# A change to a kernel

A Trainium2 kernel in raw Bass. Each change is traced through the code before it is run; then its result is given, and at the end why.

## The inputs

From the reference program:

~~~python
kernel_name = 'mk_recurrent_d1_jaxref_r4_cca3bb'
_drawn_inputs = setup_inputs
def setup_inputs(seed: int=0):
    np.random.seed(seed)
    _w = jnp.asarray
    def _L0_attn_setup():
        import jax, jax.numpy as jnp
        import numpy as np
        BATCH, SEQ, D_MODEL, N_HEADS, D_HEAD = (2, 512, 512, 16, 128)
        ATTN_SCALE = np.sqrt(D_HEAD).astype(np.float32)
        IGNORE = jnp.float32(-100000.0)
        key = jax.random.key(seed)
        ks = jax.random.split(key, 5)
        init = 1.0 / np.sqrt(D_MODEL)
        return {'x': jax.random.normal(ks[0], (BATCH, SEQ, D_MODEL), jnp.float32), 'W_Q': jax.random.normal(ks[1], (N_HEADS, D_MODEL, D_HEAD), jnp.float32) * init, 'W_K': jax.random.normal(ks[2], (N_HEADS, D_MODEL, D_HEAD), jnp.float32) * init, 'W_V': jax.random.normal(ks[3], (N_HEADS, D_MODEL, D_HEAD), jnp.float32) * init, 'W_O': jax.random.normal(ks[4], (N_HEADS, D_HEAD, D_MODEL), jnp.float32) * init, 'b_Q': jnp.zeros((N_HEADS, D_HEAD), jnp.float32), 'b_K': jnp.zeros((N_HEADS, D_HEAD), jnp.float32), 'b_V': jnp.zeros((N_HEADS, D_HEAD), jnp.float32), 'b_O': jnp.zeros((D_MODEL,), jnp.float32)}
    _L0_attn_in = _L0_attn_setup()
    def _L0_ffn_setup():
        import jax, jax.numpy as jnp
        import numpy as np
        HIDDEN = 512
        INTER = 1408
        B, S = (2, 512)
        def _ternary(key, shape):
            return jax.random.randint(key, shape, -1, 2).astype(jnp.float32)
        key = jax.random.key(seed)
        ks = jax.random.split(key, 7)
        x = jax.random.normal(ks[0], (B, S, HIDDEN), dtype=jnp.float32)
        gate_w = _ternary(ks[1], (INTER, HIDDEN))
        up_w = _ternary(ks[2], (INTER, HIDDEN))
        down_w = _ternary(ks[3], (HIDDEN, INTER))
        gate_s = jax.random.uniform(ks[4], (INTER,), minval=0.01, maxval=0.1, dtype=jnp.float32)
        up_s = jax.random.uniform(ks[5], (INTER,), minval=0.01, maxval=0.1, dtype=jnp.float32)
        down_s = jax.random.uniform(ks[6], (HIDDEN,), minval=0.01, maxval=0.1, dtype=jnp.float32)
        return {'x': x, 'gate_w': gate_w, 'up_w': up_w, 'down_w': down_w, 'gate_s': gate_s, 'up_s': up_s, 'down_s': down_s}
    _L0_ffn_in = _L0_ffn_setup()
    _d = {'L0_attn_x': _L0_attn_in['x'], 'L0_attn_W_Q': _L0_attn_in['W_Q'], 'L0_attn_W_K': _L0_attn_in['W_K'], 'L0_attn_W_V': _L0_attn_in['W_V'], 'L0_attn_W_O': _L0_attn_in['W_O'], 'L0_attn_b_Q': _L0_attn_in['b_Q'], 'L0_attn_b_K': _L0_attn_in['b_K'], 'L0_attn_b_V': _L0_attn_in['b_V'], 'L0_attn_b_O': _L0_attn_in['b_O'], 'L0_ffn_gate_w': _L0_ffn_in['gate_w'], 'L0_ffn_up_w': _L0_ffn_in['up_w'], 'L0_ffn_down_w': _L0_ffn_in['down_w'], 'L0_ffn_gate_s': _L0_ffn_in['gate_s'], 'L0_ffn_up_s': _L0_ffn_in['up_s'], 'L0_ffn_down_s': _L0_ffn_in['down_s']}
    _x0 = _d['L0_attn_x']
    _d['L0_attn_x'] = jax.random.normal(jax.random.fold_in(jax.random.key(seed), 1), (4, 512, 512), dtype=_x0.dtype)
    del _x0
    return _d
def setup_inputs(seed=0):
    import zlib
    import numpy as np
    out = dict(_drawn_inputs(seed))
    spreads = {'L0_attn_b_Q': (0.0, 0.315),
     'L0_attn_b_K': (0.0, 0.8),
     'L0_attn_b_V': (0.0, 0.1),
     'L0_attn_b_O': (0.0, 0.1)}
    factors = {}
    for name, (base, spread) in spreads.items():
        noise = np.random.default_rng([zlib.crc32(name.encode()), seed]).standard_normal(out[name].shape)
        drawn = base * np.exp(spread * noise) if base else spread * noise
        out[name] = jnp.asarray(drawn.astype(out[name].dtype))
    for name, factor in factors.items():
        out[name] = (out[name] * factor).astype(out[name].dtype)
    return out
~~~

## The kernel

This version passes the check below. Parts that the changes do not touch are left out, as marked.

~~~python
from contextlib import ExitStack
import concourse.bass as bass
from concourse import mybir
ALU = mybir.AluOpType
ACT = mybir.ActivationFunctionType
AX_X = mybir.AxisListType.X
F32 = mybir.dt.float32
F16 = mybir.dt.float16
ds = bass.ds
P = 128
B, S, D = 4, 512, 512
T = B * S
H, E = 16, 128
F = 1408
KT = D // P
TT = S // P
MT = F // P
HG = 4
NU = B * H
TAIL = T // P - TT
TAIL_ADDED = (H // HG - 1) * (T // P)
TAIL_HOMES = 6
POOL_TILES = 10
# ... lines 24 to 27 left out
HALF = S // 2
GROUPS = H // HG
SLOTS = 16
FFN_SLOTS = 29
SPLITS = 25
SUMS = 12
SLOT_SPLITS = [(0, (0,)), (0, (1,)), (0, (2, 3)), (0, (4,)), (0, (5, 6)),
# ... lines 35 to 39 left out
SLOT_LOADS = {3: (0, 1), 4: (3, 2), 8: (0, 1), 9: (3, 2), 12: (0, 1), 13: (3, 2), 14: (0, 1), 15: (2, 3)}
LAG = 5
UNIT_SLOTS = FFN_SLOTS - LAG
# ... lines 43 to 49 stand in the diff
TAIL_PAIRS = V_PAIRS - T // P // 2
SPLIT_OF = [0, 2, 3, 0, 1, 3, 2]
ROW_TURNS = 16 * 2
FB = 3
WS = 16.0
SCORE_SCALE = float(E) ** -0.5 / WS ** 2
# ... lines 56 to 58 left out
SCORE_TILES = [(3, 0, 0, 0), (2, 1, 0, 512), (0, 1, 384, 896), (1, 2, 0, 1024)]
P_AT = {i: at for i, _, _, at in SCORE_TILES}
# ... lines 61 to 67 left out
FIRST_CHECKED = 2
PASSES = ((0, 0), (0, 1), (1, 0))
EXACT_STATIONARY = ((0, 0), (0, 1))
EXACT_MOVING = ((0, 0), (1, 0))
def build(nc, x, ffn_w, attn_w, cols, b_o, down_s, out):
    x_chunks = x.rearrange("(c t p) d -> c p t d", t=TT, p=P)
    x_tiles = x.rearrange("(t p) d -> t p d", p=P)
    out_tiles = out.rearrange("(t p) d -> t p d", p=P)
# ... lines 76 to 81 left out
    with ExitStack() as ctx:
        def sb(name, shape, dt):
            return ctx.enter_context(nc.sbuf_tensor(name, shape, dt))
        def sem(name):
            return ctx.enter_context(nc.semaphore(name))
# ... lines 87 to 92 left out
        x_in, at = carve(at, TT * D, F32)
# ... lines 94 to 98 left out
        x_in = x_in.rearrange("p (t d) -> p t d", t=TT)
        HT = [ht.rearrange("p (a s n) -> p a s n", a=2, s=3)[:, part] for part in (0, 1)]
# ... lines 101 to 112 left out
        acc, at = carve(53248 - 2 * (T // P) * D, (T // P) * D, F32)
        WO = wo.rearrange("p (k s n) -> p k s n", k=HG, s=2)
# ... lines 115 to 128 left out
        acc = acc.rearrange("p (t d) -> p t d", d=D)
# ... lines 130 to 143 left out
        silu_last, x_last = slots(xt_all, 0), slots(st_all, 0)
# ... lines 145 to 156 left out
        Q = [sb(f"Q_{n}", [P, S], F16) for n in ("hi", "lo")]
        K = [sb(f"K_{n}", [P, S], F16) for n in ("hi", "lo")]
# ... lines 159 to 165 left out
        b_o_rows = sb("b_o_rows", [P, D], F32)
        down_rows = sb("down_rows", [P, D], F32)
        W_OUT = [w_out[:, 0:1024], w_out[:, 1024:2048], down_rows[:].bitcast(F16), b_o_rows[:].bitcast(F16)]
# ... lines 169 to 186 left out
        bank = [ctx.enter_context(nc.psum_tensor(f"bank{i}", [P, 512], F32)) for i in range(8)]
        GATE, UP, XB, DOWN = bank[0], bank[1], bank[2:4], bank[4:8]
        QB, KB, VB, OB = bank[2], bank[3], bank[1], bank[7]
        SC, ZB = [bank[0], bank[4], bank[5]], bank[6]
        LAST = [QB, KB, OB, VB]
        LAST_Z = [bank[4], bank[5]]
        def out_bank(t):
            return VB if t in (57, 59) else OB
        V_BANKS = {0: (SC[0], SC[1])}
        def v_banks(p):
            return V_BANKS.get(p, (VB, SC[2]))
        def xt_bank(k):
# ... lines 199 to 205 left out
        x_loaded = [sem(f"x_loaded{i}") for i in range(TT)]
# ... lines 207 to 237 left out
        park_done = sem("park_done")
# ... lines 239 to 252 left out
        p4_mm = sem("p4_mm")
# ... lines 254 to 257 left out
        p7_ok = sem("p7_ok")
# ... lines 259 to 261 left out
        k_lo = sem("k_lo")
# ... lines 263 to 268 left out
        out_added = sem("out_added")
# ... lines 270 to 276 left out
        gaps_ok = sem("gaps_ok")
        transposing = sem("transposing")
        pt_ok = [sem("pt_hi_ok"), sem("pt_lo_ok")]
# ... lines 280 to 286 stand in the diff
        end_add = sem("end_add")
        base_mul = sem("base_mul")
        base_ok = sem("base_ok")
        last_mm = sem("last_mm")
        last_mul = sem("last_mul")
        pool_sum = sem("pool_sum")
        last_sum = sem("last_sum")
        last_stored = sem("last_stored")
# ... lines 295 to 299 left out
        def split_rows_out(g, j, e, part):
            rows = W_OUT[OUT_OF[nth_split(g, j, e)]]
            if j < 2:
                return rows.rearrange("p (h s n) -> p h s n", h=HG, s=2)[:, :, part, :]
# ... lines 304 to 312 left out
        def split_to(g, j, e):
            if j < 2:
                return qk_w[g * HG:(g + 1) * HG, :, e, j, :].rearrange("h p n -> p h n")
            return v_w[g, :, V_ORDER.index(e)] if j == 2 else o_w[g, :, e]
        def split_from(g, j, e):
            rows = W_OUT[OUT_OF[nth_split(g, j, e)]]
            return rows.rearrange("p (h n) -> p h n", h=HG) if j < 2 else rows
        def halves(tile, half):
            return tile[:, half * HALF:(half + 1) * HALF]
        def head_of(u):
            return (u // (T // P)) * HG + u % HG
        def bias_of(kind, u):
            return biases[:, ds(head_of(u) + kind * H, 1)]
        def last_z_part(part, half):
            u = NU - 1
            return Z[part][:, (u // HG) % 2, u % HG, half * 2 * P:(half + 1) * 2 * P]
        block = ctx.enter_context(nc.Block())
        @block.sync
        def _(sp):
            def load_x(c):
                for t in range(TT):
                    sp.dma_start(x_in[:, t], x_tiles[TT * c + t]).then_inc(x_loaded[t], 16)
            def load_ffn(m):
# ... lines 336 to 342 stand in the diff
            load_ffn(2)
            sp.dma_start(down_rows[:], down_s.partition_broadcast(P)).then_inc(const_loaded, 16)
            sp.dma_start(b_o_rows[:], b_o.partition_broadcast(P)).then_inc(const_loaded, 16)
# ... lines 346 to 348 left out
            load_x(1)
            for m in range(5, MT):
                load_ffn(m)
            def turn_rows(j, to, c, load=None):
                for part, split in ((0, xs_hi), (1, xs_lo)):
                    sp.wait_ge(split, TT * (j + 1))
                    if part == 1 and load is not None:
                        load_x(load)
                    sp.dma_start_transpose(out=to[part][:, c].rearrange("p t k q -> p (t k) q"),
# ... lines 358 to 361 left out
            def store_w(g, j, e):
                n = nth_split(g, j, e)
                sp.wait_ge(w_lo, n + 1)
                sp.dma_start(split_to(g, j, e), split_from(g, j, e)).then_inc(w_stored[OUT_OF[n]], 16)
# ... lines 366 to 377 left out
            def wait_stored(splits):
                for b in range(4):
                    if b in OUT_OF[:splits]:
                        sp.wait_ge(w_stored[b], 16 * OUT_OF[:splits].count(b))
# ... lines 382 to 411 left out
            def load_qk(u):
                wait_stored(nth_split(u // (T // P), 2, 0))
# ... lines 414 to 447 left out
            for u in range(NU):
# ... lines 449 to 451 left out
                if u % (T // P) == LAG and u > LAG:
                    sp.wait_ge(out_mm, u - LAG)
                    load_wo(u // (T // P))
                if (u + 3) % (T // P) == 0 and u + 3 < NU:
                    load_wv((u + 3) // (T // P), 2)
                if LAG < u <= LAST_SLOT_UNIT + 1:
                    weight_traffic(UNIT_SLOTS + u - 1)
# ... lines 459 to 461 left out
                if (u + 4) % (T // P) == 0 and u + 4 < NU:
                    load_wv((u + 4) // (T // P), 1)
                if (u + 5) % (T // P) == 0 and u + 5 < NU:
                    load_wv((u + 5) // (T // P), 0)
# ... lines 466 to 475 stand in the diff
            nc.gpsimd.memset(mask[:], 0.0).then_inc(blank_ok, 1)
            nc.gpsimd.memset(minus_half[:], -0.5).then_inc(blank_ok, 1)
            nc.gpsimd.memset(ones[:], 1.0).then_inc(ident_ok, 1)
# ... lines 479 to 481 left out
            nc.gpsimd.affine_select(out=mask[:, S - P:], in_=mask[:, S - P:], compare_op=ALU.is_ge, fill=MASKED, base=0,
                                    pattern=[[-1, P]], channel_multiplier=1).then_inc(ident_ok, 1)
            pool.wait_ge(const_loaded, 48)
            nc.gpsimd.tensor_scalar(ffn_scales[:], cols_in[:, 3 * H:], 1.0 / WS, None, ALU.mult).then_inc(const_scaled, 1)
            nc.gpsimd.tensor_scalar(biases[:], cols_in[:, 0:3 * H], WS, None, ALU.mult).then_inc(const_scaled, 1)
            nc.gpsimd.tensor_scalar(down_rows[:], down_rows[:], 1.0 / WS, None, ALU.mult).then_inc(const_scaled, 1)
            for c in range(1, B + 1):
# ... lines 489 to 491 left out
                if c > 1:
                    first = 0 if c == B else 1
                    pool.wait_ge(rstd_step, 3 * min(c, B - 1) + 4)
                    for t in (2, 3):
                        pool.wait_ge(x_loaded[t], 16 * (c + 1))
                        nc.gpsimd.tensor_scalar(x_in[:, t], x_in[:, t], moments_all[:, first, t, 0:1], rstd_all[:, first, t:t + 1],
                                                ALU.subtract, ALU.mult).then_inc(xn_pool_ok, 1)
            pool.wait_ge(score_mm, 1)
# ... lines 500 to 508 stand in the diff
                g, i = divmod(slot, SLOTS)
                j, splits = SLOT_SPLITS[i]
# ... lines 511 to 514 left out
            def sum_weights(slot):
                g, i = divmod(slot, SLOTS)
                j, _ = SLOT_SPLITS[i]
                for nth in SLOT_SUMS.get(i, ()):
                    to, a, b = ((0, 1, 0), (1, 3, 1), (3, 3, 0), (2, 2, 3))[nth]
# ... lines 520 to 526 left out
                    nc.gpsimd.tensor_tensor(w_in[:, to], w_in[:, a], w_in[:, b], ALU.subtract).then_inc(w_sum, 1)
            for u in range(LAG - 1, LAST_SLOT_UNIT + 1):
                keys_done(u)
                if u >= LAG:
# ... lines 531 to 533 left out
            def load_last(t):
                pool.dma_start(x_last[:, t], x_tiles[TAIL + t]).then_inc(last_loaded[t], 16)
                pool.dma_start(silu_last[:, t], parked_tiles[TAIL + t]).then_inc(last_loaded[t], 16)
            def load_tail(t):
                if t >= TAIL_HOMES:
                    pool.wait_ge(stored[t % TAIL_HOMES], 16)
                pool.dma_start(x_again(t), x_tiles[t]).then_inc(tail_loaded[t % TAIL_HOMES], 16)
# ... lines 541 to 544 left out
            def base(t):
                pool.wait_ge(out_added, TAIL_ADDED)
                pool.wait_ge(last_loaded[t], 32)
                nc.gpsimd.tensor_tensor(acc[:, TAIL + t], acc[:, TAIL + t], silu_last[:, t], ALU.mult).then_inc(base_mul, 1)
                pool.wait_ge(base_mul, t + 1)
                nc.gpsimd.tensor_tensor(acc[:, TAIL + t], acc[:, TAIL + t], x_last[:, t], ALU.add).then_inc(base_ok, 1)
            def finish(t):
                pool.wait_ge(tail_loaded[t % TAIL_HOMES], 32 * (t // TAIL_HOMES + 1))
                pool.wait_ge(out_added, TAIL_ADDED + t + 1)
                nc.gpsimd.tensor_tensor(silu_again(t), acc[:, t], silu_again(t), ALU.mult).then_inc(tail_mul, 1)
                pool.wait_ge(tail_mul, t + 1)
                nc.gpsimd.tensor_tensor(silu_again(t), silu_again(t), x_again(t), ALU.add).then_inc(tail_add, 1)
                pool.wait_ge(tail_add, t + 1)
                pool.dma_start(out_tiles[t], silu_again(t)).then_inc(stored[t % TAIL_HOMES], 16)
# ... lines 559 to 583 left out
            for t in (0, 1):
                pool.wait_ge(last_mul, t + 1)
                nc.gpsimd.tensor_tensor(silu_last[:, t], silu_last[:, t], acc[:, TAIL + t],
                                        ALU.add).then_inc(pool_sum, 1)
            for i in range(TAIL_HOMES):
                pool.wait_ge(stored[i], 16 * len(range(i, POOL_TILES, TAIL_HOMES)))
        @block.tensor
        def _(pe):
            def product(out, stationary, moving, tiles, first=True, last=True, passes=PASSES, partial=False):
                for n, k in enumerate(tiles):
                    for i, (a, b) in enumerate(passes):
                        mm = nc.tensor.matmul(out, stationary(a, k), moving(b, k),
                                              start=first and n == 0 and i == 0,
                                              stop=last and n == len(tiles) - 1 and i == len(passes) - 1,
                                              skip_group_check=partial)
                return mm
# ... lines 600 to 609 left out
            def down(c, m, slot, tiles, start, stop, exact):
                for t in tiles:
                    if start and not (isinstance(c, int) and c == 0):
                        pe.wait_ge(down_scaled, TT * (c - 1) + t + 1)
                    mm = product(DOWN[t][:], lambda a, _: HT[a][:, slot, t * P:(t + 1) * P],
                                 lambda b, _: FW[b][:, m, 2, :], [0], start, stop,
                                 EXACT_MOVING if exact else PASSES)
                    if stop:
                        mm.then_inc(down_mm, 1)
            def step(c, m, slot, before, exact, split_weights=False, before_up=None, after_up=None):
                n = MT * c + m
                first, final = (isinstance(before[1], int) and before[1] == v for v in (0, MT - 1))
# ... lines 622 to 673 left out
            for k in range(KT):
                pe.wait_ge(xt_lo, k + 1)
                mm = project_ffn(GATE, 0, 0, 0, False, [k], k == 0, k == KT - 1)
            mm.then_inc(gate_mm, 1)
            pe.wait_ge(fw_lo, 2)
            project_ffn(UP, 1, 0, 0, False).then_inc(up_mm, 1)
            def check(m):
                pe.wait_ge(lo_summed, m)
                first = isinstance(m, int) and m == FIRST_CHECKED
# ... lines 683 to 697 left out
            with pe.Fori(1, (MT - 1) // 2) as i:
                for par in range(2):
                    checked_step(2 * i + par, par)
            PRODUCTS = {1: (B11, XT, 0, 0, QB, True), 2: (B21, XT, 2, 0, KB, True), 3: (B22, ST, 2, 0, QB, False),
                        4: (T4, XT, 2, 1, KB, False), 5: (T1, ST, 2, 1, QB, False), 6: (T2, ST, 0, 0, QB, False),
                        7: (T3, ST, 0, 1, KB, True)}
            def head_product(n, name, signal):
                combo, rows, k0, half, to, first = PRODUCTS[name]
                product(to[:, 0:HALF], lambda a, k: QKW[:, n % 2, combo, k, a, :],
                        lambda b, k: rows[b][:, (n // HG) % B, 2 * half:2 * half + 2, k0 + k, :],
                        range(2), first, True, partial=True).then_inc(signal, 1)
            def v_product(p, name):
                combo, rows, k0, half, to, first = PRODUCTS[name]
# ... lines 711 to 721 stand in the diff
                if n > 0:
# ... lines 723 to 731 stand in the diff
                        score_tile(g, ((1, 0),), False, False)
# ... lines 733 to 739 stand in the diff
                if v_sums:
                    pe.wait_ge(v_sum, v_sums)
                score_tile(3)
            def weigh_v(u):
                def part(a, b, j, first=False, last=False):
                    return nc.tensor.matmul(ZB[:, j * P:], V[a][:, (u // HG) % 2, j, ds((u % HG) * E, E)],
                                            PT[b][:, (J_STEP + 1) * j:J_STEP * j + TT, :].rearrange("p i q -> p (i q)"),
                                            start=first, stop=last)
                pe.wait_ge(pt_ok[0], 16 * (u + 1))
                for j in range(TT):
                    part(0, 0, j, first=j == 0)
                    part(1, 0, j)
                pe.wait_ge(pt_ok[1], 16 * (u + 1))
                for j in range(TT):
                    mm = part(0, 1, j, last=j == TT - 1)
                mm.then_inc(z_mm, 1)
            def weigh_last_v():
# ... lines 757 to 759 left out
                for half in (0, 1):
                    keys = range(2 * (half + 1))
                    for j in keys:
                        i0 = max(j, 2 * half)
                        mm = product(LAST_Z[half][:, (i0 - 2 * half) * P:2 * P],
                                     lambda a, _: V[a][:, (u // HG) % 2, j, ds((u % HG) * E, E)],
# ... lines 766 to 774 stand in the diff
                loads = p // (V_PAIRS // GROUPS) + 1
                pe.wait_ge(qk_loaded, 16 * (n + 1))
                pe.wait_ge(q_lo, 2 * n)
                pe.wait_ge(k_lo, 2 * n)
                if u > 0:
                    head_product(n, 1, p1_mm)
                    head_product(n, 2, p2_mm)
# ... lines 782 to 790 left out
                head_product(n, 6, p6_mm)
                pe.wait_ge(sum_ok, 3 * n + 1)
                head_product(n, 7, p7_mm)
                if v:
                    pe.wait_ge(exp_ok, 2 * n)
                    v_product(p, 2 if opens else 7)
                else:
# ... lines 798 to 811 stand in the diff
                    pe.wait_ge(v_copied, 3 * p + 1)
                    v_product(p, 6)
                elif v:
                    pe.wait_ge(v_sum, 3 * p + 2)
                    v_product(p, 3)
                if out:
                    project_out_tile(u - LAG, (1, 2, 3))
                if u == NU - 2:
                    project_out_tile(u - LAG + 1)
# ... lines 821 to 826 left out
            def project_out_tile(t, heads=range(HG)):
                if heads[0] == 0:
                    if isinstance(t, int) and t == 0:
                        pe.wait_ge(down_scaled, TT * B)
                    else:
                        pe.wait_ge(out_added, t - 1 if t >= 57 else t)
                    pe.wait_ge(wo_loaded, 16 * (t // (T // P) + 1))
                mm = project_out(out_bank(t)[:], t, heads, heads[0] == 0, heads[-1] == HG - 1)
                if heads[-1] == HG - 1:
                    mm.then_inc(out_mm, 1)
# ... lines 837 to 849 left out
            pe.wait_ge(p7_ok, 1)
# ... lines 851 to 871 left out
            pe.wait_ge(k_lo, 2)
            head_product(1, 1, p1_mm)
            head_product(1, 2, p2_mm)
# ... lines 875 to 882 left out
            for t in range(TT - 1):
                if t >= 2:
                    pe.wait_ge(out_added, 57 + t)
                project_out(LAST[t][:], 60 + t, range(2), last=False)
            pe.wait_ge(z_lo, NU - 1)
            for t in range(TT - 1):
                project_out(LAST[t][:], 60 + t, [2], first=False, last=False)
            pe.wait_ge(exp_ok, 2 * NU)
            weigh_last_v()
            for half in (0, 1):
                pe.wait_ge(z_lo, NU + half)
# ... lines 894 to 901 stand in the diff
                act.wait_ge(ffn_loaded[m % FB], 16 * (m // FB + 1))
                for w in range(3):
                    nc.scalar.activation(FW[0][:, m, w, :], FFN_IN[m % FB][:, w], ACT.Copy, scale=WS).then_inc(fw_hi, 1)
# ... lines 905 to 910 left out
            def scale_weights(slot):
                g, i = divmod(slot, SLOTS)
                j, _ = SLOT_SPLITS[i]
                for b in SLOT_SCALES.get(i, ()):
                    act.wait_ge(w_loaded[b], 16 * (4 * g + j + 1))
                    nc.scalar.activation(w_in[:, b], w_in[:, b], ACT.Copy, scale=WS).then_inc(w_scaled, 1)
            def split_weights(slot):
                g, i = divmod(slot, SLOTS)
                j, splits = SLOT_SPLITS[i]
                for e in splits:
                    n = nth_split(g, j, e)
                    if j < 3 and e >= 3:
                        act.wait_ge(w_sum, SUMS * g + 4 * j + e - 2)
                    else:
                        act.wait_ge(w_scaled, 4 * (4 * g + j) + (SPLIT_OF[e] if j < 3 else e) + 1)
# ... lines 926 to 932 stand in the diff
                nc.scalar.activation(std[:], var_eps[:], ACT.Sqrt).then_inc(std_ok, 1)
            def split_x(k):
                act.wait_ge(xt_mm, k + 1)
                nc.scalar.activation(XT[0][:, 0, :, k, :], xt_rows(k), ACT.Copy).then_inc(xt_hi, 1)
            def split_rows(j, tiles):
                if j > 0 and tiles[0] == (2 if j == 2 * (B - 1) else 0):
                    act.wait_ge(rows_turned, ROW_TURNS * j)
                for t in tiles:
# ... lines 941 to 950 left out
                    nc.scalar.activation(XS[0][:, t], x_in[:, t], ACT.Copy).then_inc(xs_hi, 1)
# ... lines 952 to 955 left out
            def park(c):
                act.wait_ge(down_silu, TT * (c + 1))
                act.dma_start(parked_chunks[c], ffn_out).then_inc(park_done, 16)
# ... lines 959 to 969 left out
            def store_weights(slot):
                g, i = divmod(slot, SLOTS)
                j, splits = SLOT_SPLITS[i]
                for e in splits:
                    n = nth_split(g, j, e)
                    act.wait_ge(w_lo, n + 1)
                    act.dma_start(split_to(g, j, e), split_from(g, j, e)).then_inc(w_stored[OUT_OF[n]], 16)
            def later_step(c, m):
# ... lines 978 to 991 left out
                    split_rows(2 * c - 1, (0, 1) if m == 1 else (2, 3))
                if m == 7 and c < B - 1:
# ... lines 994 to 999 stand in the diff
            split_ffn(0)
            for k in range(KT):
# ... lines 1002 to 1021 left out
            def first_query_hi(n):
                act.wait_ge(sum_ok, 3 * n + 1)
                nc.scalar.activation(halves(Q[0], 0), sums[:, 0], ACT.Copy).then_inc(q_hi, 1)
            def copy_p1(n):
                act.wait_ge(p1_mm, n + 1)
                nc.scalar.activation(sums[:, 0], halves(QB, 0), ACT.Identity, bias=bias_of(0, n)).then_inc(s1_ok, 1)
            def copy_u2_p7(n):
                act.wait_ge(p6_mm, n + 1)
                nc.scalar.activation(sums[:, 1], halves(QB, 0), ACT.Identity, bias=bias_of(0, n)).then_inc(u2_ok, 1)
                act.wait_ge(p7_mm, n + 1)
                nc.scalar.activation(sums[:, 2], halves(KB, 0), ACT.Identity, bias=bias_of(1, n)).then_inc(p7_ok, 1)
            def second_key_hi(n):
                act.wait_ge(sum_ok, 3 * n + 2)
                nc.scalar.activation(halves(K[0], 1), sums[:, 2], ACT.Copy).then_inc(k_hi, 1)
            def second_query_hi(n):
                act.wait_ge(sum_ok, 3 * n + 3)
                nc.scalar.activation(halves(Q[0], 1), sums[:, 1], ACT.Copy).then_inc(q_hi, 1)
            def first_key_hi(n):
                act.wait_ge(p3_mm, n + 1)
                nc.scalar.activation(halves(K[0], 0), halves(QB, 0), ACT.Identity, bias=bias_of(1, n)).then_inc(k_hi, 1)
            def v_rows(p, half):
                return V[0][:, (p // 2) % 2, p % 2 + 2 * half, :]
            def copy_v(p, i):
                name = (1, 6, 7)[i]
                act.wait_ge(vp_mm[name], p + 1)
                if p > 1 and i > 0:
                    act.wait_ge(v_lo, 3 * p)
                nc.scalar.activation(v_parts(p)[:, i], v_banks(p)[0 if i < 2 else 1][:, 0:HALF], ACT.Copy).then_inc(v_copied, 1)
            def first_v_hi(p):
                act.wait_ge(v_sum, p + 1 if p < 2 else 3 * p + 1)
                nc.scalar.activation(halves(v_rows(p, 0), 0), v_parts(p)[:, 0], ACT.Copy).then_inc(v_hi, 1)
            def second_v_hi(p):
                act.wait_ge(vp_mm[3], p + 1)
                nc.scalar.activation(halves(v_rows(p, 0), 1), v_banks(p)[0][:, 0:HALF], ACT.Copy).then_inc(v_hi, 1)
# ... lines 1056 to 1058 left out
            def exps(n):
                for g, (i, b_, col, at) in enumerate(SCORE_TILES):
                    width = (i + 1) * P
                    if g != 2:
                        act.wait_ge(maxed, TT * n + EXP_AFTER[g])
                    e = nc.scalar.activation(probs[:, at:at + width], SC[b_][:, col:col + width], ACT.Exp,
# ... lines 1065 to 1068 left out
            def split_probs(n, groups):
                if groups[0] == 0 and not (isinstance(n, int) and n == 0):
                    act.wait_ge(pt_ok[0], 16 * n)
                for g in groups:
                    i, _, _, at = SCORE_TILES[g]
                    if i >= TT - 2:
                        act.wait_ge(inverted, 2 * n + TT - i)
                    nc.scalar.activation(query_blocks(0, i), probs_by_block(i, at), ACT.Copy,
                                         scale=inv_sum[:, i:i + 1]).then_inc(p_hi, 1)
            def split_z(u):
                act.wait_ge(z_mm, u + 1)
                nc.scalar.activation(Z[0][:, (u // HG) % 2, u % HG, :], ZB[:], ACT.Identity,
                                     bias=bias_of(2, u)).then_inc(z_hi, 1)
            def unit(u, weights):
                n, p = u + 1, (u + 3) // 2
                v, opens = p < V_PAIRS, u % 2 == 1
                if u > 0:
# ... lines 1086 to 1096 stand in the diff
                    split_weights(weights)
                second_key_hi(n)
                second_query_hi(n)
# ... lines 1100 to 1102 left out
                if v and opens:
                    first_v_hi(p)
                    copy_v(p, 1)
# ... lines 1106 to 1115 left out
            copy_v(0, 0)
            copy_v(1, 0)
# ... lines 1118 to 1141 left out
        def _(dve):
# ... lines 1143 to 1159 left out
            def sum_weights(slot):
                g, i = divmod(slot, SLOTS)
                j, _ = SLOT_SPLITS[i]
                for nth in SLOT_SUMS.get(i, ()):
                    to, a, b = ((0, 1, 0), (1, 3, 1), (3, 3, 0), (2, 2, 3))[nth]
# ... lines 1165 to 1171 left out
                    nc.vector.tensor_tensor(w_in[:, to], w_in[:, a], w_in[:, b], ALU.subtract).then_inc(w_sum, 1)
            def kept(c):
                first = 0 if c in (0, B) else 1
                return moments_all[:, first], rstd_all[:, first]
            def token_stats(c, tiles):
                for t in tiles:
                    dve.wait_ge(x_loaded[t], 16 * (c + 1))
                    nc.vector.bn_stats(out=stats[:, t], in_=x_in[:, t]).then_inc(stats_ok, 1)
            def variances(c):
                moments, _ = kept(c)
# ... lines 1182 to 1185 left out
                nc.vector.tensor_scalar(var_eps[:], moments[:, :, 1], EPS, None, ALU.add).then_inc(var_ok, 1)
            def scale_x(c, tiles):
# ... lines 1188 to 1190 left out
                for t in tiles:
                    if c == B:
                        dve.wait_ge(x_loaded[t], 16 * (B + 1))
                    nc.vector.tensor_scalar(x_in[:, t], x_in[:, t], moments[:, t, 0:1], rstd[:, t:t + 1],
                                            ALU.subtract, ALU.mult).then_inc(xn_ok, 1)
            def invert_std(c):
# ... lines 1197 to 1202 left out
                nc.vector.tensor_tensor(newton_a[:], rstd0[:], rstd0[:], ALU.mult).then_inc(rstd_step, 1)
                dve.wait_ge(rstd_step, done + 1)
                nc.vector.scalar_tensor_tensor(out=newton_b[:], in0=newton_a[:], scalar=-0.5, in1=var_eps[:],
                                               op0=ALU.mult, op1=ALU.mult).then_inc(rstd_step, 1)
                dve.wait_ge(rstd_step, done + 2)
                nc.vector.scalar_tensor_tensor(out=kept(c)[1], in0=newton_b[:], scalar=1.5, in1=rstd0[:],
                                               op0=ALU.add, op1=ALU.mult).then_inc(rstd_step, 1)
# ... lines 1210 to 1214 left out
            def split_rows(j, tiles):
                for t in tiles:
                    dve.wait_ge(xs_hi, TT * j + (t + 2) % TT + 1 if j == 2 * (B - 1) else TT * j + t + 1)
                    nc.vector.tensor_tensor(XS[1][:, t], x_in[:, t], XS[0][:, t], ALU.subtract).then_inc(xs_lo, 1)
            def combine_rows(nth, second):
                a11, a12 = x_in[:, 0:2, 0:HALF], x_in[:, 0:2, HALF:D]
                a21, a22 = x_in[:, 2:4, 0:HALF], x_in[:, 2:4, HALF:D]
                if not second:
# ... lines 1223 to 1227 left out
                    nc.vector.tensor_tensor(a22, a21, a22, ALU.add).then_inc(s_ok, 1)
# ... lines 1229 to 1234 left out
            def scale_down(c, tiles):
                for t in tiles:
                    dve.wait_ge(down_mm, TT * c + t + 1)
                    if t == 0 and not (isinstance(c, int) and c == 0):
                        dve.wait_ge(park_done, 16 * c)
                    nc.vector.tensor_tensor(ffn_out[:, t], DOWN[t][:], down_rows[:], ALU.mult).then_inc(down_scaled, 1)
            def step(c, m, slot, down_of=None, amid=None):
# ... lines 1242 to 1246 left out
                nc.vector.scalar_tensor_tensor(out=hidden, in0=UP[:], scalar=ffn_scales[:, ds(MT + m, 1)],
                                               in1=silu_gate, op0=ALU.mult, op1=ALU.mult).then_inc(hidden_ok, 1)
# ... lines 1249 to 1293 left out
            def check(m):
                n = m - FIRST_CHECKED
                dve.wait_ge(lo_mm, n + 1)
                if n == 0:
                    nc.vector.tensor_reduce(lo_total[:], XB[0][0:1, 0:m + 1], AX_X, ALU.add).then_inc(lo_known, 1)
                else:
                    nc.vector.tensor_tensor(lo_total[:], XB[0][0:1, 0:1], lo_total[:], ALU.add).then_inc(lo_known, 1)
# ... lines 1301 to 1327 left out
            def first_query_sum(n):
                dve.wait_ge(s1_ok, n + 1)
                dve.wait_ge(p2_mm, n + 1)
                nc.vector.tensor_tensor(sums[:, 0], halves(KB, 0), sums[:, 0], ALU.add).then_inc(sum_ok, 1)
            def second_key_sum(n):
                dve.wait_ge(p7_ok, n + 1)
                dve.wait_ge(p5_mm, n + 1)
                nc.vector.tensor_tensor(sums[:, 2], halves(QB, 0), sums[:, 2], ALU.add).then_inc(sum_ok, 1)
            def second_query_sum(n):
                dve.wait_ge(u2_ok, n + 1)
                dve.wait_ge(p4_mm, n + 1)
                nc.vector.tensor_tensor(sums[:, 1], halves(KB, 0), sums[:, 1], ALU.add).then_inc(sum_ok, 1)
            def first_query_lo(n):
                dve.wait_ge(q_hi, 2 * n + 1)
                nc.vector.tensor_tensor(halves(Q[1], 0), sums[:, 0], halves(Q[0], 0), ALU.subtract).then_inc(q_lo, 1)
            def second_key_lo(n):
                dve.wait_ge(k_hi, 2 * n + 1)
                nc.vector.tensor_tensor(halves(K[1], 1), sums[:, 2], halves(K[0], 1), ALU.subtract).then_inc(k_lo, 1)
            def second_query_lo(n):
                dve.wait_ge(q_hi, 2 * n + 2)
                nc.vector.tensor_tensor(halves(Q[1], 1), sums[:, 1], halves(Q[0], 1), ALU.subtract).then_inc(q_lo, 1)
            def first_key_lo(n):
                dve.wait_ge(k_hi, 2 * n + 2)
                nc.vector.scalar_tensor_tensor(out=halves(K[1], 0), in0=halves(QB, 0), scalar=bias_of(1, n),
                                               in1=halves(K[0], 0), op0=ALU.add, op1=ALU.subtract).then_inc(k_lo, 1)
            def sum_v(p, i):
# ... lines 1354 to 1356 left out
                nc.vector.tensor_tensor(v_parts(p)[:, part], v_banks(p)[bank_][:, 0:HALF], v_parts(p)[:, part],
                                        ALU.add).then_inc(v_sum, 1)
# ... lines 1359 to 1372 left out
            def maxima(n):
                for g, (i, b_, col, _) in enumerate(SCORE_TILES):
                    width = (i + 1) * P
# ... lines 1376 to 1378 left out
                    nc.vector.tensor_tensor_reduce(
                        out=SC[b_][:, col:col + width], in0=SC[b_][:, col:col + width], in1=mask[:, S - width:],
                        scale=-SCORE_SCALE, scalar=NO_MIN, op0=ALU.add, op1=ALU.min,
                        accum_out=neg_max[:, i:i + 1]).then_inc(maxed, 1)
            def invert_sums(n, half):
                cols_ = (slice(TT - 1, TT), slice(0, TT - 1))[half]
                dve.wait_ge(exp_ok, 2 * n + half + 1)
                nc.vector.reciprocal(inv_sum[:, cols_], row_sum[:, cols_]).then_inc(inverted, 1)
            def split_probs(n, groups):
                if groups[0] == 0 and not (isinstance(n, int) and n == 0):
                    dve.wait_ge(pt_ok[1], 16 * n)
                for g in groups:
                    i, _, _, at = SCORE_TILES[g]
                    dve.wait_ge(p_hi, TT * n + g + 1)
                    nc.vector.scalar_tensor_tensor(out=query_blocks(1, i), in0=probs_by_block(i, at),
                                                   scalar=inv_sum[:, i:i + 1], in1=query_blocks(0, i),
                                                   op0=ALU.mult, op1=ALU.subtract).then_inc(p_lo, 1)
            def split_z(u):
                dve.wait_ge(z_hi, u + 1)
                at = (u // HG) % 2
                nc.vector.scalar_tensor_tensor(out=Z[1][:, at, u % HG, :], in0=ZB[:], scalar=bias_of(2, u),
                                               in1=Z[0][:, at, u % HG, :], op0=ALU.add,
                                               op1=ALU.subtract).then_inc(z_lo, 1)
# ... lines 1402 to 1408 stand in the diff
                v, opens = p < V_PAIRS, u % 2 == 1
# ... lines 1410 to 1417 stand in the diff
                    sum_v(p, 0 if opens else 1)
                second_key_lo(n)
                second_query_sum(n)
# ... lines 1421 to 1435 left out
                if u >= LAG:
                    add_out(u - LAG)
# ... lines 1438 to 1440 left out
            second_key_sum(0)
# ... lines 1442 to 1454 left out
            first_query_sum(1)
            dve.wait_ge(ident_ok, 3)
            maxima(0)
# ... lines 1458 to 1464 stand in the diff
            add_out(58)
            split_z(62)
            add_out(59)
            for t in range(POOL_TILES, TAIL):
                dve.wait_ge(tail_loaded[t % TAIL_HOMES], 32 * (t // TAIL_HOMES + 1))
                dve.wait_ge(out_added, TAIL_ADDED + t + 1)
                nc.vector.tensor_tensor(silu_again(t), acc[:, t], silu_again(t), ALU.mult).then_inc(end_mul, 1)
                dve.wait_ge(end_mul, t - POOL_TILES + 1)
                nc.vector.tensor_tensor(silu_again(t), silu_again(t), x_again(t), ALU.add).then_inc(end_add, 1)
            for half in (0, 1):
                dve.wait_ge(z_hi, NU + half)
# ... lines 1476 to 1491 stand in the diff
    import concourse.bacc as bacc
    from concourse.bass_utils import run_bass_kernel_spmd
    x = np.ascontiguousarray(L0_attn_x).reshape(T, D)
    def up_like(w):
        return np.asarray(w).reshape(MT, P, KT, P).transpose(0, 3, 2, 1).reshape(MT, P, 1, 512)
    down = np.asarray(L0_ffn_down_w).T.reshape(MT, P, 1, D)
    ffn_w = np.ascontiguousarray(np.concatenate([up_like(L0_ffn_gate_w), up_like(L0_ffn_up_w), down], axis=2))
    def by_feature(w):
        return np.asarray(w).reshape(H // HG, HG, KT, P, E).transpose(0, 2, 3, 1, 4).reshape(H // HG, KT, P, HG * E)
    w_o = np.asarray(L0_attn_W_O).reshape(H // HG, HG, E, D)
    w_v, w_q, w_k = (by_feature(w) for w in (L0_attn_W_V, L0_attn_W_Q, L0_attn_W_K))
    def macros(g):
        for k in (0, 1):
            yield from (w_q[g, k], w_k[g, k], w_q[g, 2 + k], w_k[g, 2 + k])
        for k in (0, 2):
            for half in (slice(0, 256), slice(256, 512)):
                yield np.concatenate([w_v[g, k][:, half], w_v[g, k + 1][:, half]], axis=1)
        yield from w_o[g]
    attn_w = np.ascontiguousarray(np.stack([w for g in range(H // HG) for w in macros(g)]))
    cols = np.ascontiguousarray(np.concatenate(
        [np.asarray(b).T for b in (L0_attn_b_Q, L0_attn_b_K, L0_attn_b_V)]
# ... lines 1513 to 1521 left out
~~~

## The check

Each version is built for the chip and then run in the instruction-level simulator with its race detector on. The run must end, and the outputs must be finite and agree with the reference within bounds. A version can fail by a data race, a semaphore race, a deadlock, NaN or inf, wrong values, a read of memory that it has not written, or a refusal by the build. The simulator fills memory that was never written with NaN and refuses most reads of bytes that still belong to an earlier tile.

## Change 1, to the kernel above

~~~diff
--- before.py
+++ after.py
@@ -43,7 +43,10 @@
 LAST_SLOT_UNIT = SLOTS * GROUPS - 1 - UNIT_SLOTS
 SPLIT_ORDER = [(g, j, e) for g in range(GROUPS) for j in range(4) for e in range(7 if j < 3 else 4)]
 FFN_SPLITS = sum(len(SLOT_SPLITS[i % SLOTS][1]) for i in range(FFN_SLOTS))
-OUT_OF = [n % 2 if n < FFN_SPLITS else (n - FFN_SPLITS) % 4 for n in range(len(SPLIT_ORDER))]
+ROWS_FREE_SLOT = UNIT_SLOTS + T // P + LAG + 1
+THREE_ROWS = sum(len(SLOT_SPLITS[i % SLOTS][1]) for i in range(ROWS_FREE_SLOT))
+OUT_OF = [n % 2 if n < FFN_SPLITS else (n - FFN_SPLITS) % 3 if n < THREE_ROWS else (n - THREE_ROWS) % 4
+          for n in range(len(SPLIT_ORDER))]
 B11, B21, B22, T1, T3, T2, T4 = range(7)
 V_ORDER = [B11, B21, T2, T3, T1, T4, B22]
 V_PAIRS = T // P // 2 * (H // HG)
@@ -280,7 +283,6 @@
         z_mm = sem("z_mm")
         z_hi = sem("z_hi")
         z_lo = sem("z_lo")
-        acc_ready = sem("acc_ready")
         tail_loaded = [sem(f"tail_loaded{i}") for i in range(TAIL_HOMES)]
         last_loaded = [sem(f"last_loaded{i}") for i in range(TT)]
         end_mul = sem("end_mul")
@@ -336,7 +338,8 @@
                 if m >= FB:
                     sp.wait_ge(fw_lo, 3 * (m - FB + 1))
                 sp.dma_start(FFN_IN[m % FB], ffn_w[m]).then_inc(ffn_loaded[m % FB], 16)
-            load_x(0)
+            for t in (0, 1):
+                sp.dma_start(x_in[:, t], x_tiles[t]).then_inc(x_loaded[t], 16)
             load_ffn(0)
             sp.dma_start(cols_in[:], cols).then_inc(const_loaded, 16)
             load_ffn(1)
@@ -466,10 +469,13 @@
             for t in range(POOL_TILES, TAIL):
                 sp.wait_ge(end_add, t - POOL_TILES + 1)
                 sp.dma_start(out_tiles[t], silu_again(t)).then_inc(last_stored, 16)
-            for t in range(TT):
+            for t in range(TT - 1):
                 sp.wait_ge(pool_sum if t < 2 else last_sum, t % 2 + 1)
                 sp.dma_start(out_tiles[TAIL + t], silu_last[:, t]).then_inc(last_stored, 16)
-            sp.wait_ge(last_stored, 16 * (TT + TAIL - POOL_TILES))
+            for side in (0, 1):
+                sp.wait_ge(last_sum, 2 + side)
+                sp.dma_start(halves(out_tiles[T // P - 1], side), halves(silu_last[:, TT - 1], side)).then_inc(last_stored, 16)
+            sp.wait_ge(last_stored, 16 * (TT + 1 + TAIL - POOL_TILES))
         @block.gpsimd
         def _(pool):
             nc.gpsimd.memset(ident[:], 0.0).then_inc(blank_ok, 1)
@@ -500,9 +506,6 @@
             for part in (0, 1):
                 for at, blocks in GAPS:
                     nc.gpsimd.memset(P_SPLIT[part][:, at:at + blocks, :], 0.0).then_inc(gaps_ok, 1)
-            pool.wait_ge(park_done, 16 * B)
-            with pool.Fori(0, T // P) as t:
-                nc.gpsimd.tensor_copy(acc[:, t], b_o_rows[:]).then_inc(acc_ready, 1)
             def keys_done(u):
                 pool.wait_ge(k_lo, 2 * (u + 2))
             def split_weights(slot):
@@ -711,11 +714,11 @@
                 out = v_banks(p)[0 if to is QB else 1]
                 product(out[:, 0:HALF], lambda a, k: rows[a][:, (p // 2) % B, p % 2 + 2 * half, k0 + k, :],
                         lambda b, k: WV[combo][:, k, b, :], range(2), first, True, partial=True).then_inc(vp_mm[name], 1)
-            def score_tile(g, passes=PASSES, first=True, last=True):
+            def score_tile(g, passes=PASSES, first=True, last=True, lo=0, hi=S):
                 i, b_, col, _ = SCORE_TILES[g]
-                width = (i + 1) * P
-                mm = product(SC[b_][:, col:col + width], lambda a, _: Q[a][:, i * P:(i + 1) * P],
-                             lambda b, _: K[b][:, 0:width], [0], first, last, passes)
+                hi = min(hi, (i + 1) * P)
+                mm = product(SC[b_][:, col + lo:col + hi], lambda a, _: Q[a][:, i * P:(i + 1) * P],
+                             lambda b, _: K[b][:, lo:hi], [0], first, last, passes, partial=not (first and last))
                 if last and i != 2:
                     mm.then_inc(score_mm, 1)
             def scores(n, keys_hi_first=False, v_sums=0):
@@ -723,9 +726,12 @@
                     pe.wait_ge(exp_ok, 2 * n)
                 if keys_hi_first:
                     pe.wait_ge(q_hi, 2 * (n + 1))
+                    pe.wait_ge(k_lo, 2 * n + 1)
+                    for g in (0, 1):
+                        score_tile(g, ((0, 0), (0, 1)), True, False, lo=HALF)
                     pe.wait_ge(k_hi, 2 * (n + 1))
                     for g in (0, 1):
-                        score_tile(g, ((0, 0),), True, False)
+                        score_tile(g, ((0, 0),), True, False, hi=HALF)
                 pe.wait_ge(q_lo, 2 * (n + 1))
                 if keys_hi_first:
                     for g in (0, 1):
@@ -733,7 +739,7 @@
                 pe.wait_ge(k_lo, 2 * (n + 1))
                 for g in (0, 1):
                     if keys_hi_first:
-                        score_tile(g, ((0, 1),), False, True)
+                        score_tile(g, ((0, 1),), False, True, hi=HALF)
                     else:
                         score_tile(g)
                 score_tile(2)
@@ -766,9 +772,10 @@
                                      lambda b, _: PT[b][:, J_STEP * j + i0:J_STEP * j + 2 * half + 2, :]
                                      .rearrange("p i q -> p (i q)"), [0], j == 0, j == keys[-1])
                     mm.then_inc(z_mm, 1)
-            def project_out(to, t, heads=range(HG), first=True, last=True):
+            def project_out(to, t, heads=range(HG), first=True, last=True, side=None):
+                cols_ = slice(0, D) if side is None else slice(side * HALF, (side + 1) * HALF)
                 return product(to, lambda a, j: Z[a][:, (t // TT) % 2, j, ds((t % TT) * P, P)],
-                               lambda b, j: WO[:, j, b, :], heads, first, last)
+                               lambda b, j: WO[:, j, b, cols_], heads, first, last, partial=side is not None)
             def unit(u):
                 n, p = u + 1, (u + 3) // 2
                 v, opens, out = p < V_PAIRS, u % 2 == 1, u >= LAG
@@ -798,14 +805,18 @@
                     project_out_tile(u - LAG, (0,))
                 pe.wait_ge(u2_ok, n + 1)
                 head_product(n, 5, p5_mm)
+                if u == 0:
+                    pe.wait_ge(p7_ok, n + 1)
+                    head_product(n, 4, p4_mm)
                 if v and not opens:
                     pe.wait_ge(wv_loaded[2], 48 * loads)
                     pe.wait_ge(v_copied, 3 * p + 3)
                     v_product(p, 4)
                 if v and out:
                     project_out_tile(u - LAG, (0,))
-                pe.wait_ge(p7_ok, n + 1)
-                head_product(n, 4, p4_mm)
+                if u > 0:
+                    pe.wait_ge(p7_ok, n + 1)
+                    head_product(n, 4, p4_mm)
                 pe.wait_ge(sum_ok, 3 * n + 2)
                 head_product(n, 3, p3_mm)
                 if v and opens:
@@ -894,8 +905,10 @@
                 for t in (2 * half, 2 * half + 1):
                     if t == TT - 1:
                         pe.wait_ge(out_added, 57 + t)
-                    project_out(LAST[t][:], 60 + t, range(HG) if t == TT - 1 else [HG - 1],
-                                first=t == TT - 1).then_inc(last_mm, 1)
+                        for side in (0, 1):
+                            project_out(halves(LAST[t], side), 60 + t, range(HG), side=side).then_inc(last_mm, 1)
+                    else:
+                        project_out(LAST[t][:], 60 + t, [HG - 1], first=False).then_inc(last_mm, 1)
         @block.scalar
         def _(act):
             def split_ffn(m):
@@ -926,7 +939,7 @@
                     if OUT_OF[n] in OUT_OF[:n]:
                         act.wait_ge(w_stored[OUT_OF[n]], 16 * OUT_OF[:n].count(OUT_OF[n]))
                     if OUT_OF[n] == 3:
-                        act.wait_ge(acc_ready, T // P)
+                        act.wait_ge(out_added, T // P)
                     nc.scalar.activation(split_rows_out(g, j, e, 0), split_rows_in(j, e), ACT.Copy).then_inc(w_hi, 1)
             def root():
                 act.wait_ge(var_ok, 1)
@@ -994,6 +1007,8 @@
                     split_rows(2 * c, (0, 1, 2))
                 if m in (7, 8) and c == B - 1:
                     split_rows(2 * c, (2, 3) if m == 7 else (0, 1))
+            for t in (2, 3):
+                act.dma_start(x_in[:, t], x_tiles[t]).then_inc(x_loaded[t], 16)
             root()
             act.wait_ge(ident_ok, 1)
             nc.scalar.activation(silu_gate[:, 0:1], ones[:], ACT.Silu)
@@ -1086,11 +1101,14 @@
                     copy_p1(n)
                 if u == 0:
                     copy_u2_p7(n)
-                split_probs(u, range(TT))
-                if u > 0:
+                    split_probs(u, (0, 1))
+                    copy_v(p, 2)
+                    split_probs(u, (2, 3))
+                else:
+                    split_probs(u, range(TT))
                     copy_u2_p7(n)
                 first_query_hi(n)
-                if v:
+                if v and u > 0:
                     copy_v(p, 0 if opens else 2)
                 if weights is not None:
                     scale_weights(weights)
@@ -1402,7 +1420,8 @@
             def add_out(t):
                 dve.wait_ge(out_mm, t + 1)
                 o = t % (T // P)
-                nc.vector.scalar_tensor_tensor(out=acc[:, o], in0=out_bank(t)[:], scalar=WS ** -2, in1=acc[:, o],
+                so_far = b_o_rows[:] if t < T // P else acc[:, o]
+                nc.vector.scalar_tensor_tensor(out=acc[:, o], in0=out_bank(t)[:], scalar=WS ** -2, in1=so_far,
                                                op0=ALU.mult, op1=ALU.add).then_inc(out_added, 1)
             def unit(u):
                 n, p = u + 1, (u + 3) // 2
@@ -1410,8 +1429,13 @@
                 invert_sums(u, 1)
                 if u > 0:
                     first_query_sum(n)
-                split_probs(u, range(TT))
-                second_key_sum(n)
+                if u == 0:
+                    split_probs(u, (0, 1))
+                    second_key_sum(n)
+                    split_probs(u, (2, 3))
+                else:
+                    split_probs(u, range(TT))
+                    second_key_sum(n)
                 first_query_lo(n)
                 late = opens and u < LAG
                 if v and not late:
@@ -1458,7 +1482,7 @@
             invert_sums(0, 0)
             for u in range(NU - 1):
                 if u == LAG:
-                    dve.wait_ge(acc_ready, T // P)
+                    dve.wait_ge(park_done, 16 * B)
                 unit(u)
             invert_sums(NU - 1, 1)
             split_probs(NU - 1, range(TT))
@@ -1476,16 +1500,23 @@
                 nc.vector.scalar_tensor_tensor(out=last_z_part(1, half), in0=LAST_Z[half][:, 0:2 * P],
                                                scalar=bias_of(2, NU - 1), in1=last_z_part(0, half),
                                                op0=ALU.add, op1=ALU.subtract).then_inc(z_lo, 1)
-            for t in range(TT):
+            for t in range(TT - 1):
                 if t == 0:
                     dve.wait_ge(base_ok, TT)
                 dve.wait_ge(last_mm, t + 1)
                 nc.vector.scalar_tensor_tensor(out=silu_last[:, t], in0=LAST[t][:], scalar=WS ** -2,
                                                in1=silu_last[:, t], op0=ALU.mult, op1=ALU.mult).then_inc(last_mul, 1)
-                if t >= 2:
-                    dve.wait_ge(last_mul, t + 1)
-                    nc.vector.tensor_tensor(silu_last[:, t], silu_last[:, t], acc[:, TAIL + t],
-                                            ALU.add).then_inc(last_sum, 1)
+            dve.wait_ge(last_mul, TT - 1)
+            nc.vector.tensor_tensor(silu_last[:, 2], silu_last[:, 2], acc[:, TAIL + 2], ALU.add).then_inc(last_sum, 1)
+            t = TT - 1
+            for side in (0, 1):
+                dve.wait_ge(last_mm, t + 1 + side)
+                nc.vector.scalar_tensor_tensor(out=halves(silu_last[:, t], side), in0=halves(LAST[t], side), scalar=WS ** -2,
+                                               in1=halves(silu_last[:, t], side), op0=ALU.mult,
+                                               op1=ALU.mult).then_inc(last_mul, 1)
+                dve.wait_ge(last_mul, t + 1 + side)
+                nc.vector.tensor_tensor(halves(silu_last[:, t], side), halves(silu_last[:, t], side),
+                                        halves(acc[:, TAIL + t], side), ALU.add).then_inc(last_sum, 1)
 def kernel(L0_attn_x, L0_attn_W_Q, L0_attn_W_K, L0_attn_W_V, L0_attn_W_O, L0_attn_b_Q, L0_attn_b_K, L0_attn_b_V,
            L0_attn_b_O, L0_ffn_gate_w, L0_ffn_up_w, L0_ffn_down_w, L0_ffn_gate_s, L0_ffn_up_s, L0_ffn_down_s):
     import numpy as np
~~~

### Trace

1. The hunks, in order.
- `OUT_OF`: a middle range rotates over three `W_OUT` buffers; the rotation that includes buffer 3 (`b_o_rows`) starts at `THREE_ROWS`.
- `acc_ready` is removed, with the GpSimd wait on `park_done` and the copy loop into `acc`.
- The first `x_in` load: tiles 0, 1 stay on sp, tiles 2, 3 move to act.
- sp tail: the last tile is stored in two halves; new `last_sum` waits; the `last_stored` total grows by 16.
- `score_tile` gains `lo`, `hi`, `partial`; `scores` splits the `keys_hi_first` passes by key half in `SC[0]`, `SC[1]`.
- `project_out` gains `side`; the last tile goes into `halves(LAST[3], side)`.
- PE, act and DVE `unit(0)` are reordered (`p4_mm`, `copy_v`, `second_key_sum`).
- act waits on `out_added` before writing buffer 3.
- `add_out` reads `b_o_rows` for `t < 16`; DVE waits on `park_done` at `u == LAG`.
- DVE tail: `last_mul` and `last_sum` per half.

2. `score_tile` under `keys_hi_first`, with numbers. `HALF` is 256. `SC[0]` is `bank[0]`, `SC[1]` is `bank[4]`.
- g=0 is `(3, 0, 0, 0)`: width 512. g=1 is `(2, 1, 0, 512)`: width 384.
- Stage A, `score_tile(g, ((0, 0), (0, 1)), True, False, lo=HALF)`: g=0 writes `bank[0]` columns 256:512, g=1 writes `bank[4]` columns 256:384. `start=first and n == 0 and i == 0` is true on pass (0,0), so these columns hold Qhi·Khi + Qhi·Klo with their bits set.
- Stage B, `score_tile(g, ((0, 0),), True, False, hi=HALF)`: columns 0:256 of the same banks, all 128 partitions, and `first` is True, so `start=True` again.
- Stage C, the unchanged `score_tile(g, ((1, 0),), False, False)`: `lo=0`, `hi=min(512, width)`, the whole width, `start=False`.
- Stage D, `((0, 1),), False, True, hi=HALF`: columns 0:256 only.

3. Does the second start in stage B harm stage A's sums? The Trainium skill, "PSUM — Partial Sum Buffer", states that a first matmul clears the written-bits of the whole 2 KiB bank on the quadrants it writes, whichever columns it touches, and that a later matmul without the flag overwrites where the bit is clear. It also states that matmuls start and complete in program order, so A, B, C land in that order.
- After B: bits set on 0:256, clear on 256:512; the data of A still lies there.
- C adds Qlo·Khi on 0:256 and overwrites 256:512 (g=0) and 256:384 (g=1) with Qlo·Khi alone.
- D does not touch those columns.
- The scores of query tiles 3 and 2 against keys 256 and up lose the Qhi·Khi term. Qlo is the fp16 remainder, so those scores are near zero where scaled scores of order one belong. They stay finite, and the softmax of them is finite.

4. Does the group check stop it first? `partial=not (first and last)` is True in A, B, C and D, so each carries `skip_group_check=True`. The simulator follows the written-bits, so the overwrite in C is reproduced. No unwritten byte is read: every column of both tiles is written by A or B and again by C. The calls of `scores` are left out; the keyword, the unchanged branch lines and the new wait `k_lo >= 2 * n + 1` show the branch is live code. Each unit that takes it gives a wrong head for queries 256 to 511 of its batch.

5. The waits of stage A. It reads `K[0][:, 256:]` and `K[1][:, 256:]`. `second_key_lo` makes the increment 2n+1 of `k_lo` after `k_hi >= 2 * n + 1`, which `second_key_hi` gives, so both second halves are written. `q_hi >= 2 * (n + 1)` covers `Q[0]`. For n=1 the waits are `q_hi` 4, `k_lo` 3, `k_hi` 4. B waits for `first_key_hi`; D follows `k_lo >= 2 * (n + 1)`. `score_mm` still rises only when `last and i != 2`, in D for g=0, so its count stands. No race arises here.

6. `b_o_rows` as the seed. `add_out(t)` for t=0..15 reads it; `add_out(15)` runs in unit 20 and lifts `out_added` to 16. `UNIT_SLOTS` is 24, `ROWS_FREE_SLOT` is 24+16+5+1 = 46, which is unit 22. `OUT_OF[n] == 3` first occurs at `THREE_ROWS + 3`, in slot 46 or later, behind `act.wait_ge(out_added, T // P)`. Could that wait close a cycle? `add_out(15)` needs `out_mm` 16 from PE unit 20, which needs act work of units up to 20 only; act stands in unit 22 or later by then. Reuse waits count from `OUT_OF[:n]`, so the new rotation is followed. The load of `b_o_rows` reaches the DVE through `const_loaded >= 48` on GpSimd and `const_scaled`, whose consumers are left out. t=16 reads `acc[:, 0]`, written at t=0 and followed by the PE wait `out_added >= t` before `out_mm`.

7. The removed GpSimd block took `park_done >= 64` with it. The first write of `acc` is now `add_out(0)` in unit 5, preceded by `dve.wait_ge(park_done, 16 * B)`. GpSimd's `load_last` reads `parked_tiles`; its position and waits are left out.

8. The moved loads. Each `x_loaded[t]` still receives 16 for chunk 0, so `token_stats` waits of `16 * (c + 1)` hold. The act DMAs wait on nothing and precede `root()`. What holds `load_x(1)` is left out.

9. `unit(0)`. p=1, `opens` False. PE gives `p4_mm` before waiting `v_copied >= 6`. act runs `copy_u2_p7`, then `split_probs` (0,1), then `copy_v(1, 2)`, which needs `vp_mm[7]` 2, issued before `p5_mm` on PE, and `v_lo >= 3` from left-out DVE lines. DVE `second_key_sum(1)` needs `p7_ok` 2 and `p5_mm` 2; neither waits for `copy_v(1, 2)`. DVE groups (2,3) wait on `p_hi`, which act gives after `copy_v`; the order of `v_copied` increments is unchanged. No cycle shows in the printed lines.

10. The tail. Both sides start a group in `LAST[3]` = `bank[1]`, but side 0 is complete before side 1 starts and is never accumulated again, so only bits are lost. `last_mm` runs 1, 2, 3, then 4 and 5. DVE reads side 0 at `last_mm >= 4` while PE may write side 1 of the same bank: disjoint columns, yet a possible bank conflict, at the very end. `last_mul` waits are 3, 4, 5; `last_sum` gives 1, 2, 3 and sp waits 1, 2, 3. Stores number 2+3+2 = 7, and `16 * (4 + 1 + 12 - 10)` is 112.

11. Ranking. The overwrite of step 3 occurs on every schedule, in the attention units, and corrupts the output with finite values. The bank overlap of step 10 is only possible and depends on how the detector treats disjoint columns; if flagged, it would end the run before outputs are compared. The certain fault ranks first: the version is expected to finish with wrong values.

Verdict before the run: it gives wrong values (chance of passing: 4 in 100).

### Result

The version failed with a data race.

~~~text
PsumBankConflict: PSUM bank conflict (core 0): DVE READ(bank1) and the earlier PE WRITE(bank1) both use PSUM bank 1, partitions 0-31, and nothing orders them: the earlier instruction is PE instruction #7475 and engine DVE is only synchronized with PE instructions through #7463.
Prior Instruction I-11821 :  PE Matmult out=[dt.float32@bank1_set+256:[[512, 128], [1, 256]]] in=[dt.float16@arena_set+14592:[[53248, 128], [1, 256]], dt.float16@arena_set+23424:[[53248, 128], [1, 128]]] start_tensor_calc=False stop_tensor_calc=True tile_size=(128, 128) tile_position=(0, 0)  update:S[last_mm]++1
Current Instruction I-19145 : DVE TensorScalarPtr wait:S[last_mm]>=4 out=[dt.float32@XT_set+1536:[[8192, 128], [1, 256]]] in=[dt.float32@bank1_set:[[512, 128], [1, 256]], 0.00390625, dt.float32@XT_set+1536:[[8192, 128], [1, 256]]] op0=AluOpType.mult reverse0=False op1=AluOpType.mult reverse1=False apply_transpose=False is_tensor_scalar_addr=False is_scalar_tensor_tensor=True is_tensor_tensor_scan=False negate_second_output=False  update:S[last_mul]++1
~~~

## Trying a fix

Step 10 found it: DVE's side 0 read at `last_mm>=4` is synchronized through PE #7463, while side 1's #7475 writes bank 1. Side 1 needs another bank; `SC[0]` is free after `exp_ok`. Step 3's overwrite needs the high keys finished before stage B starts.

~~~diff
--- before.py
+++ after.py
@@ -730,4 +730,7 @@
                     for g in (0, 1):
                         score_tile(g, ((0, 0), (0, 1)), True, False, lo=HALF)
+                    pe.wait_ge(q_lo, 2 * (n + 1))
+                    for g in (0, 1):
+                        score_tile(g, ((1, 0),), False, False, lo=HALF)
                     pe.wait_ge(k_hi, 2 * (n + 1))
                     for g in (0, 1):
@@ -736,5 +739,5 @@
                 if keys_hi_first:
                     for g in (0, 1):
-                        score_tile(g, ((1, 0),), False, False)
+                        score_tile(g, ((1, 0),), False, False, hi=HALF)
                 pe.wait_ge(k_lo, 2 * (n + 1))
                 for g in (0, 1):
@@ -907,5 +910,5 @@
                         pe.wait_ge(out_added, 57 + t)
                         for side in (0, 1):
-                            project_out(halves(LAST[t], side), 60 + t, range(HG), side=side).then_inc(last_mm, 1)
+                            project_out(halves((LAST[t], SC[0])[side], side), 60 + t, range(HG), side=side).then_inc(last_mm, 1)
                     else:
                         project_out(LAST[t][:], 60 + t, [HG - 1], first=False).then_inc(last_mm, 1)
@@ -1512,5 +1515,5 @@
             for side in (0, 1):
                 dve.wait_ge(last_mm, t + 1 + side)
-                nc.vector.scalar_tensor_tensor(out=halves(silu_last[:, t], side), in0=halves(LAST[t], side), scalar=WS ** -2,
+                nc.vector.scalar_tensor_tensor(out=halves(silu_last[:, t], side), in0=halves((LAST[t], SC[0])[side], side), scalar=WS ** -2,
                                                in1=halves(silu_last[:, t], side), op0=ALU.mult,
                                                op1=ALU.mult).then_inc(last_mul, 1)
~~~

Side 1 now goes to bank 0, whose last reader is covered by `exp_ok >= 2 * NU`, so bank 1 is quiet once `last_mm` is 4. The high key columns get all three passes before stage B clears their bits. Waiting for `q_lo` earlier cannot close a cycle: PE signals nothing between the two places. The counts stand. A fault in left-out lines, hidden so far, is the remaining risk. Chance of passing: 85 in 100.

The patched version passed the check.

The run confirms that the conflict is gone and the outputs stay within bounds; the patched version was not run on a chip. Moving side 1 to bank 0 cures the fault and keeps the half-tile overlap. The score hunk, not run alone, is unproven: calls of `scores` are left out. It gives up stage B before `q_lo`; passing `False` for `first` in B would keep that. That `SC[0]` is free rests partly on left-out `exps` lines.

## Why change 1 failed

The Trainium skill, "PSUM — Partial Sum Buffer", states the rule: two engines collide on one bank and quadrant even at disjoint columns. It also states that an overlap on a chip raises a collision error and mostly gives the reader wrong data (not run). Before the change, one group filled `LAST[t][:]` and incremented `last_mm` once, after its last write, so the count of 4 covered every write.

The trace in hindsight. Step 10 found the pair and understated it: "disjoint columns, yet a possible bank conflict". Step 11 then said it "depends on how the detector treats disjoint columns". The page cited in step 3 settles this, since it guards by bank and quadrant, not by address. The printed loop puts side 1 behind the increment that the DVE waits for, so the ordering is missing on every schedule.

Step 11 also ranked by how certain each fault seemed, not by which one is reported first. Wrong values are judged only after the run ends, while the conflict is reported during it, as that step itself conceded.

Step 4 inferred "the branch is live code" while admitting that the calls of `scores` are left out, and step 11 built "The certain fault ranks first" on it. The failing run ended before outputs were compared, and the patched version changed both places at once, so neither run shows that the double start alone gives wrong values. The counts of steps 5, 6 and 10 recount correctly. Step 9 names a wait that does not run: in `copy_v(1, 2)` the line `if p > 1 and i > 0:` is false for p=1, so there is no wait for `v_lo >= 3`. Its finding that no cycle shows in the printed lines does not rest on that wait.

To carry over. When a change lets two engines use one PSUM bank and quadrant, as when one matmul group is split into column halves with a semaphore increment each, check that every access of one engine is ordered against those of the other: unordered accesses to the same bank and quadrant conflict whatever the columns. Rank such a missing order ahead of wrong values, which are compared only after the run ends.
